# A change to a kernel

A Trainium2 kernel in raw Bass. Each change is traced through the code before it is run; then its result is given, and at the end why.

## The inputs

The reference program's inputs, by name, type and shape:

~~~text
x: float32 [4, 512, 128]
ctx_1024: float32 [4, 32, 128]
mask_Bx1xSxS2_ik1: int32 [4, 1, 512, 32]
g_xattn: float32 [4]
g_ffn: float32 [4]
L0_xattn_Wq: float32 [128, 128]
L0_xattn_bq: float32 [128]
L0_xattn_Wk: float32 [128, 128]
L0_xattn_bk: float32 [128]
L0_xattn_Wv: float32 [128, 128]
L0_xattn_bv: float32 [128]
L0_xattn_Wo: float32 [128, 128]
L0_xattn_bo: float32 [128]
L0_ffn_ln_scale: float32 [128]
L0_ffn_ln_bias: float32 [128]
L0_ffn_gate_w: float32 [8, 128]
L0_ffn_Wg: float32 [8, 128, 256]
L0_ffn_Wu: float32 [8, 128, 256]
L0_ffn_Wd: float32 [8, 256, 128]
L0_ffn_sWg: float32 [128, 256]
L0_ffn_sWu: float32 [128, 256]
L0_ffn_sWd: float32 [256, 128]
L1_xattn_ln1_g: float32 [128]
L1_xattn_ln1_b: float32 [128]
L1_xattn_ln2_g: float32 [128]
L1_xattn_ln2_b: float32 [128]
L1_xattn_Wq: float32 [128, 128]
L1_xattn_Wk: float32 [128, 128]
L1_xattn_Wv: float32 [128, 128]
L1_xattn_Wfc: float32 [128, 128]
L1_ffn_router_w: float32 [128, 8]
L1_ffn_w1: float32 [8, 128, 512]
L1_ffn_w2: float32 [8, 512, 128]
L1_ffn_bias: float32 [1, 1, 128]
L2_xattn_Wv: float32 [8, 8]
L2_xattn_Wk: float32 [8, 8]
L2_xattn_Wq: float32 [8, 8]
L2_xattn_Wout: float32 [128, 128]
L2_xattn_bout: float32 [128]
L2_ffn_router_w: float32 [8, 128]
L2_ffn_expert_bias: float32 [8]
L2_ffn_w1: float32 [8, 256, 128]
L2_ffn_w3: float32 [8, 256, 128]
L2_ffn_w2: float32 [8, 128, 256]
L2_ffn_sw1: float32 [2, 256, 128]
L2_ffn_sw3: float32 [2, 256, 128]
L2_ffn_sw2: float32 [2, 128, 256]
L3_xattn_Wq: float32 [128, 128]
L3_xattn_bq: float32 [128]
L3_xattn_Wv: float32 [128, 128]
L3_xattn_bv: float32 [128]
L3_ffn_Wr: float32 [128, 8]
L3_ffn_W1: float32 [8, 128, 512]
L3_ffn_b1: float32 [8, 512]
L3_ffn_W2: float32 [8, 512, 128]
L3_ffn_b2: float32 [8, 128]
~~~

## The kernel

This version passes the check below. Parts that the changes do not touch are left out, as marked.

~~~python
import concourse.bass as bass
from concourse import mybir
from contextlib import ExitStack
F32 = mybir.dt.float32
BF16 = mybir.dt.bfloat16
I32 = mybir.dt.int32
U32 = mybir.dt.uint32
ALU = mybir.AluOpType
ACT = mybir.ActivationFunctionType
AX = mybir.AxisListType
P = 128
B, S, D, KEYS = 4, 512, 128, 32
# ... lines 13 to 16 left out
HEADS, HD = 16, 8
HC = P // KEYS
NC = HEADS // HC
VW = HC * HD + HC
# ... lines 21 to 37 left out
def flamingo(nc, x_d, ctx_d, mask_d, cols_d, rows_d, attnw_d, small_d, w1_d, w2_d, b1_d, b2_d, out_d):
    ctx = ExitStack()
    with ctx:
# ... lines 41 to 49 left out
        ctxR = sb("ctxR", [P, 2, B, HC, KEYS])
# ... lines 51 to 53 left out
        small = sb("small", [P, 3, HD])
        blockw = sb("blockw", [P, 3, P])
# ... lines 56 to 65 left out
        kblk = sb("kblk", [P, B, HEADS, KEYS])
        vblk = sb("vblk", [P, B, NC, VW])
        v3 = sb("v3", [KEYS, B, D])
# ... lines 69 to 71 left out
        prob = sb("prob", [P, 2, HEADS, KEYS])
        probT = sb("probT", [P, 2, NC, P])
# ... lines 74 to 86 left out
        mx = sb("mx", [P, 2, HEADS])
        rinv = sb("rinv", [P, 2, HEADS])
        maskT = sb("maskT", [KEYS, TOK], BF16)
        every = sb("every", [KEYS, HEADS, KEYS], BF16)
        xfT = sb("xfT", [P, TOK])
        mask_i = xfT[0:KEYS, :].bitcast(I32)
# ... lines 93 to 100 left out
        place = sb("place", [P, GT, 2, E])
# ... lines 102 to 128 left out
        lgs = place[:, :, 0, :]
# ... lines 130 to 132 left out
        headmask = sb("headmask", [P, HEADS])
        chunkmask = sb("chunkmask", [P, HC])
        before = sb("before", [P, P], BF16)
        onesb = sb("onesb", [P, P], BF16)
        ones = sb("ones", [1, P])
# ... lines 138 to 148 left out
        bank = [ctx.enter_context(nc.psum_tensor(f"bank{i}", [P, 512], F32)) for i in range(8)]
        slots = nc.dram_tensor("slots", [E * REGION, ROW], F32, kind="Internal").ap()
        slots1 = nc.dram_tensor("slots1", [SEG * CAP, ROW], F32, kind="Internal").ap()
# ... lines 152 to 158 left out
        WQ = [attnw[:, 0, :], attnw[:, 4, :], blockw[:, 0, :], attnw[:, 9, :]]
        WK = [attnw[:, 1, :], attnw[:, 5, :], blockw[:, 1, :], attnw[:, 10, :]]
        WV = [attnw[:, 2, :], attnw[:, 6, :], blockw[:, 2, :], attnw[:, 10, :]]
        WO = [attnw[:, 3, :], attnw[:, 7, :], attnw[:, 8, :], None]
        SCALE = [HD ** -0.5, HD ** -0.5, D ** -0.5, 1.0]
# ... lines 164 to 169 left out
        ld_heads = sem("ld_heads")
# ... lines 171 to 173 left out
        blk_done = sem("blk_done")
        tg_done = sem("tg_done")
        names = [
            "c_stat", "c_root", "c_norm", "c_t", "c_T", "c_k", "c_kT", "c_v", "c_blk",
# ... lines 178 to 185 left out
            "bo_rows", "t_x", "t_xT", "t_w", "t_h", "t_pre", "t_hid", "t_y", "t_ysb", "t_id", "t_go"]
        Z = {n: sem(n) for n in names}
        scat = [sem(f"scat{l}") for l in range(LAYERS)]
        padded = sem("padded")
        filled = [sem(f"filled{q}") for q in range(RING)]
        put = [sem(f"put{q}") for q in range(RING)]
        back = [sem(f"back{g}") for g in range(NG)]
        out_done = sem("out_done")
        def grown(per_layer, l):
            return sum(per_layer[:l])
        PRE = [TILES[0], 0, TILES[2], 0]
        STAGED = [TILES[0], 0, TILES[2], TILES[3]]
        def tile_base(l, counts=TILES):
            return grown(counts, l)
        def ring_base(l, q, n=RING):
            return 16 * sum(len(range(q, TILES[i], n)) for i in range(l))
        def g_at(l, g):
            return l * NG + g
        def n_at(l, n):
            return l * NTILE + n
# ... lines 206 to 218 stand in the diff
        FIRST_PART = [20, 0, 24, 0]
        AHEAD = [2, 0, 2, 0]
        LATE_AT = [[-10] * 5 + [-9], [], [-12] * 4 + [-11] * 3 + [-6, -5, -4], []]
        def parts_of(l, groups):
            parts = []
            for g in groups:
                parts += [(g, i) for i in range(2 * NSH[l])]
                if g > groups[0]:
                    parts.insert(len(parts) - 2 * NSH[l] + 1, (g - 1, 2 * NSH[l]))
            return parts + [(groups[-1], 2 * NSH[l])] if len(groups) else parts
        def shared_parts(l):
            return parts_of(l, range(AHEAD[l])) if NSH[l] else []
        def late_parts(l):
            return parts_of(l, range(AHEAD[l], NG)) if NSH[l] else []
        def shared_slot(l, g):
            return 2 * (g % 2) if NSH[l] == 1 else 0
        def last_step(l):
            return int(max(AT[l]["place"], AT[l]["scatter"] + 3) + 0.5) + PERIOD[l] * (NG - 1)
        def walk(l, tile, pieces, part=None):
            for s in range(int(min(AT[l].values())) - 1, last_step(l) + 1):
# ... lines 239 to 245 left out
                if part is not None and l and NSH[l - 1]:
                    for at, (g, i) in zip(LATE_AT[l - 1], late_parts(l - 1)):
                        if at == s:
# ... lines 249 to 264 left out
        def steps(tiles, step, engine=None):
# ... lines 266 to 273 left out
        def _(sp):
# ... lines 275 to 279 left out
            sp.dma_start(rows[:], rows_d.to_broadcast([P, 5 * P + 16])).then_inc(ld_small, 16)
# ... lines 281 to 286 left out
            sp.dma_start(slots1.rearrange("(t p) d -> p t d", p=P),
                         zeros[:].unsqueeze(1).to_broadcast([P, SEG * CAP // P, ROW])).then_inc(zero_done, 16)
            for h in range(HEADS):
                sp.dma_start(small[h * HD:(h + 1) * HD], small_d).then_inc(ld_heads, 16)
# ... lines 291 to 293 left out
            for l in range(LAYERS):
                src = slots1 if l == 1 else slots
# ... lines 296 to 306 left out
                def load(s, r):
# ... lines 308 to 311 left out
                    sp.dma_start(xg[:, q, :], src[bass.ds(r, P), :]).then_inc(filled[q], 16)
# ... lines 313 to 331 left out
                if l == 1:
                    sp.dma_start(b1[:], b1_d).then_inc(ld_w[3], 16)
                    sp.dma_start(b2, b2_d.to_broadcast([P, E * D])).then_inc(ld_w[3], 16)
# ... lines 335 to 340 left out
        def _(pool):
            pool.memset(zeros[:], 0.0).then_inc(const, 1)
            pool.memset(ident[:], 0.0)
            pool.memset(headmask[:], 1.0)
# ... lines 345 to 347 left out
            pool.memset(ones[:], 1.0)
# ... lines 349 to 369 left out
            pool.affine_select(out=every[:], in_=every[:], compare_op=ALU.not_equal, fill=1.0, base=0,
                               pattern=[[0, HEADS], [-1, KEYS]], channel_multiplier=1)
            pool.affine_select(out=headmask[:], in_=headmask[:], compare_op=ALU.is_ge, fill=0.0, base=0,
                               pattern=[[-HD, HEADS]], channel_multiplier=1)
            pool.affine_select(out=chunkmask[:], in_=chunkmask[:], compare_op=ALU.is_ge, fill=0.0, base=0,
                               pattern=[[-KEYS, HC]], channel_multiplier=1)
            pool.drain()
            pool.affine_select(out=headmask[:], in_=headmask[:], compare_op=ALU.is_ge, fill=0.0, base=HD - 1,
                               pattern=[[HD, HEADS]], channel_multiplier=-1)
            pool.affine_select(out=chunkmask[:], in_=chunkmask[:], compare_op=ALU.is_ge, fill=0.0, base=KEYS - 1,
                               pattern=[[KEYS, HC]], channel_multiplier=-1)
# ... lines 381 to 414 left out
            def scatter_rows(k, half):
                def scatter(l, g):
# ... lines 417 to 429 left out
                return scatter
            def context(l, g):
                pool.wait_ge(Z["c_stat"], 1)
                roots(GT, GT + 1, Z["c_root"])
            for l in range(LAYERS):
                at = AT[l]
                walk(l, lambda l, s: None, [
                    (at["stats"], GROUPS, root),
                    (at["context"] if l == 0 else 0, (0,) if l == 0 else (), context),
                    (at["stats_r"], GROUPS, root_routed),
                    *[(at["scatter"] + 2 * k + half, GROUPS, scatter_rows(k, half))
                      for k in range(TOPK[l]) for half in range(2)]])
                base = tile_base(l)
                for s in range(TILES[l]):
                    pool.wait_ge(Z["t_ysb"], s + (base + 1))
                    pool.wait_ge(Z["t_id"], s + (base + 1))
                    pool.sem_inc(Z["t_go"], 1)
                    pool.indirect_dma_start(
                        out=result[:, :], out_offset=bass.IndirectOffsetOnAxis(ap=row[:, s % TURN:s % TURN + 1], axis=0),
                        in_=ysb[:, s % RING, :], in_offset=None,
                        bounds_check=2 * TOK - 1, oob_is_err=False).then_inc(put[s % RING], 16)
        @block.tensor
        def _(pe):
# ... lines 453 to 459 stand in the diff
                    pe.wait_ge(Z["c_norm"], 1)
                    pe.transpose(out[:, P:2 * P], ctxn[:], ident[:]).then_inc(Z["c_t"], 1)
                    pe.wait_ge(Z["c_T"], 1)
                    pe.wait_ge(ld_small, 16 * 3)
                    pe.matmul(out[:, 3 * P:3 * P + E], C["ffn_b"].to_broadcast([P, P]), router[0], start=True, stop=True)
                if l == 1:
                    pe.wait_ge(ld_attn, 16)
                if l == 2:
                    pe.wait_ge(blk_done, 1)
                pe.matmul(out[:, 0:P], WK[l], src[:], start=True, stop=True).then_inc(Z["c_k"], 1)
# ... lines 470 to 490 stand in the diff
            def queries(l, g):
                pe.wait_ge(Z["a_xT"], g_at(l, g) + 1)
                if l == g == 0:
                    pe.wait_ge(ld_small, 16 * 3)
                pe.matmul(bank[0][:], WQ[l], xT[:], start=True, stop=True).then_inc(Z["a_q"], 1)
            def tile(l, s):
                if l == 3:
                    return
                if 0 <= s - 1 < NTILE:
                    n, N = s - 1, n_at(l, s - 1)
                    pe.wait_ge(Z["a_exp"], N + 1)
                    if N >= 1:
                        pe.wait_ge(Z["a_pT"], N)
                    pt = prob[:, n % 2].rearrange("p (c j) k -> p c (j k)", c=NC)
                    for c in range(NC):
                        last = pe.transpose(bank[4][:, c * P:(c + 1) * P], pt[:, c, :], ident[:])
                    last.then_inc(Z["a_pt"], 1)
                if 0 <= s - 3 < NTILE:
                    n, N = s - 3, n_at(l, s - 3)
                    pe.wait_ge(Z["a_oT"], N + 1)
                    if N >= 1:
                        pe.wait_ge(Z["a_x"], N)
                    if l != 1:
                        if n == 0:
                            pe.wait_ge(Z["bo_rows"], 1 + l // 2)
                        pe.matmul(bank[7][:, 0:P], onesb[:], bo_rows[:, l // 2, :], start=True, stop=False)
                    pe.matmul(bank[7][:, 0:P], oT[:, n % 2, :], WO[l], start=l == 1, stop=True).then_inc(Z["a_pr"], 1)
# ... lines 518 to 525 stand in the diff
                        pe.wait_ge(Z["s_x"], NG)
                    out = bank[2 + n % 2][:]
                    last = pe.matmul(out, qT[:, g % 2, n % GT * P:(n % GT + 1) * P],
                                     kblk[:, g].rearrange("p h k -> p (h k)"), start=True, stop=l != 2)
                    if l == 2:
                        last = pe.matmul(out, maskT[:, n * P:(n + 1) * P], every[:].rearrange("k h i -> k (h i)"),
                                         start=False, stop=True)
                    last.then_inc(Z["a_s"], 1)
                if 0 <= s - 1 < NTILE:
                    n, N = s - 1, n_at(l, s - 1)
                    pe.wait_ge(Z["a_pT"], N + 1)
                    if N >= 1:
                        pe.wait_ge(Z["a_o"], N)
                    for c in range(NC):
                        last = pe.matmul(bank[6][:, c * VW:(c + 1) * VW], probT[:, n % 2, c, :], vblk[:, n // GT, c, :],
                                         start=True, stop=True)
                    last.then_inc(Z["a_pv"], 1)
                if 0 <= s - 2 < NTILE:
                    n, N = s - 2, n_at(l, s - 2)
                    pe.wait_ge(Z["a_o"], N + 1)
                    if N >= 1:
                        pe.wait_ge(Z["a_oT"], N)
                    pe.transpose(bank[5][:, 0:P], o[:, n % 2, :], ident[:]).then_inc(Z["a_ot"], 1)
            def scores3(l, g):
# ... lines 550 to 555 stand in the diff
                                     kT[:, g * KEYS:(g + 1) * KEYS], start=True, stop=True)
                last.then_inc(Z["a_s"], 1)
            def transpose3(l, g):
                pe.wait_ge(Z["a_o"], n_at(3, g) + 1)
                pe.wait_ge(Z["a_pT"], n_at(3, g))
                for t in range(GT):
                    last = pe.transpose(bank[4][0:KEYS, t * P:(t + 1) * P], prob[:, 0, t, :], ident[:])
                last.then_inc(Z["a_pt"], 1)
            def values3(l, g):
                pe.wait_ge(Z["a_pT"], n_at(3, g) + 1)
                pe.wait_ge(Z["a_x"], n_at(3, g))
                for t in range(GT):
                    last = pe.matmul(bank[6][:, t * P:(t + 1) * P], probT[0:KEYS, 0, t, :], v3[:, g, :],
                                     start=True, stop=True)
                last.then_inc(Z["a_pr"], 1)
            def transpose_routed(l, g):
                pe.wait_ge(Z["r_sc"], g_at(l, g) + 1)
                if g_at(l, g) and (l < 3 or g == 0):
                    pe.wait_ge(Z["r_pos"], g_at(l, g))
                elif l == 3:
# ... lines 576 to 579 left out
            def logits(l, g):
# ... lines 581 to 583 left out
                src = xfT[:, g * S:(g + 1) * S]
                w = router[l] if l else router0[:]
                for t in range(GT):
                    last = pe.matmul(bank[BANK_R[l][1]][:, t * E:(t + 1) * E], src[:, t * P:(t + 1) * P], w,
                                     start=True, stop=True)
                last.then_inc(Z["r_lg"], 1)
            def ranks(l, g):
# ... lines 591 to 594 left out
                def add(out, w, counts, n, start=False, stop=False):
                    if l == 1:
                        return pe.matmul(out, w[:], counts.to_broadcast([P, n, 2, E]), start=start, stop=stop)
                    for k in range(TOPK[l]):
                        last = pe.matmul(out, w[:], counts[:, :, k:k + 1, :].to_broadcast([P, n, 2, E]),
                                         start=start and k == 0, stop=stop and k == TOPK[l] - 1)
                    return last
                pe.matmul(out, onesb[:], row_base[l == 1][:].unsqueeze(1).to_broadcast([P, GT, 2, E]), start=True, stop=False)
                for u in range(g):
                    add(out, onesb, gsum[:, u:u + 1], GT)
                for t in range(GT - 1):
                    add(out[:, t + 1:], onesb, picks[:, g, t:t + 1], GT - 1 - t)
                last = add(out, before, picks[:, g], GT, stop=True)
                if g == NG - 1:
                    total = bank[BANK_R[l][2]][:, GT * SEG:(GT + 1) * SEG].rearrange("p (t k e) -> p t k e", t=1, k=2)
                    for u in range(g):
                        add(total, onesb, gsum[:, u:u + 1], 1, start=u == 0)
                    for t in range(GT):
                        last = add(total, onesb, picks[:, g, t:t + 1], 1, stop=t == GT - 1)
                last.then_inc(Z["r_rank"], 1)
            def spread_tables(l):
                if l == 1:
                    return
                n = TILES[l]
                pe.wait_ge(Z["m_diag"], max(1, l))
                pe.matmul(bank[BANK_R[l][2]][:, 0:3 * n].rearrange("p (i n) -> p i n", i=3), onesb[:],
                          diagonals[:, :, 0:n], start=True, stop=True).then_inc(Z["m_row"], 1)
            def shared(l, g, i):
                n = 2 * (NG * grown(NSH, l) + NSH[l] * g) + i
                if i < 2 * NSH[l]:
# ... lines 625 to 631 stand in the diff
                              start=True, stop=True)
                    pe.matmul(bank[4 + c][:], w1[l][:, E + j, (2 + c) * P:(3 + c) * P], xfT[:, g * S:(g + 1) * S],
                              start=True, stop=True).then_inc(Z["s_h"], 1)
                    return
                pe.wait_ge(Z["s_act"], n)
                pe.wait_ge(Z["a_x"], n_at(l, NTILE))
                m = (0 if l == 0 else NG) + g
                if m >= 2:
                    pe.wait_ge(Z["s_x"], m - 1)
                if g >= AHEAD[l]:
                    pe.wait_ge(Z["t_ysb"], tile_base(l + 1))
                h0 = shared_slot(l, g)
                for t in range(GT):
                    for c in range(i):
                        last = pe.matmul(bank[6 + g % 2][:, t * P:(t + 1) * P], hsh[:, h0 + c, t * P:(t + 1) * P],
                                         w2[l][:, E * 2 + c, :], start=c == 0, stop=c == i - 1)
                last.then_inc(Z["s_y"], 1)
            def experts(l):
                base = tile_base(l)
                sbase = tile_base(l, STAGED)
                nf = FC[l]
                w1f = w1[l][:].rearrange("p e n -> p (e n)")
                w2f = w2[l][:].rearrange("p c n -> p (c n)")
                def transpose_x(k):
                    q = k % RING
                    pe.wait_ge(filled[q], 16 * (k // RING + 1) + ring_base(l, q))
                    pe.transpose(bank[k % 2][:, 0:P], xg[:, q, 0:D], ident[:]).then_inc(Z["t_x"], 1)
                def first(k, e):
                    p = k % 2
                    pe.wait_ge(Z["t_xT"], k + (base + 1))
                    if l != 1:
                        pe.wait_ge(Z["t_w"], k + (sbase + 1))
                    weights = w1f[:, e * WIDE:(e + 1) * WIDE] if l == 1 else wide[:, p]
                    for c in range(WIDE // P):
                        last = pe.matmul(bank[2 + p][:, c * P:(c + 1) * P], weights[:, c * P:(c + 1) * P], xgT[:, p, :],
                                         start=True, stop=True)
# ... lines 668 to 675 stand in the diff
                        last = pe.matmul(bank[6 + k % 2][:, 0:D], hid[:, k % 2, c * P:(c + 1) * P],
                                         w2f[:, bass.ds(e * (nf * D) + c * D, D)], start=c == 0, stop=c == nf - 1)
                    last.then_inc(Z["t_y"], 1)
                n = TILES[l]
                def step(k, e):
                    if k < n:
                        transpose_x(k)
                    if 0 <= k - 1 < n:
                        first(k - 1, e[k - 1])
                    if 0 <= k - 2 < n:
                        second(k - 2, e[k - 2])
                steps(n, step, (mybir.EngineType.PE, l))
# ... lines 688 to 696 stand in the diff
                    (at["tokens_r"], GROUPS, transpose_routed),
                    (at["logits"], GROUPS, logits),
                    (at["ranks"], GROUPS, ranks)], shared)
                pe.wait_ge(ld_w[l], 16 * (4 if l == 3 else 2))
                rest_of_parts(l, shared, spread_tables)
                pe.wait_ge(Z["m_tab"], l + 1)
                experts(l)
        @block.scalar
        def _(act):
            act.wait_ge(const, 1)
            def preload(function):
# ... lines 708 to 714 stand in the diff
                    preload(ACT.Exp)
                    act.wait_ge(Z["c_t"], 1)
                    act.copy(ctxT[:], src[:, 0:P])
                    act.activation(ctxTn[:], src[:, P:2 * P], ACT.Identity, bias=C["ln1_b"],
                                       scale=C["ln1_g"])
                    act.drain()
                    for i, keys in enumerate((ctxT, ctxTn)):
                        for b in range(B):
                            last = act.copy(ctxR[:, i, b], keys[:, b * KEYS:(b + 1) * KEYS].unsqueeze(1)
                                            .to_broadcast([P, HC, KEYS]))
                    last.then_inc(Z["c_T"], 1)
                act.wait_ge(Z["c_k"], l + 1)
                if l in (0, 3):
                    act.activation(kT[:], src[:, 0:P], ACT.Identity,
# ... lines 729 to 736 stand in the diff
                                          scale=rstd[:, lo + t:lo + t + 1])
                last.then_inc(done, 1)
            def scale_tokens(l, g):
                act.wait_ge(Z["a_root"], g_at(l, g) + 1)
                if g_at(l, g):
                    act.wait_ge(Z["a_xt"], g_at(l, g))
                scale(lambda t: xn[:, t, :], lambda t: x[:, g * GT + t, :], 0, Z["a_sc"])
            def scale_routed(l, g):
                act.wait_ge(Z["r_root"], g_at(l, g) + 1)
                scale(lambda t: pay[:, 0, g * GT + t, 0:D], lambda t: x[:, g * GT + t, :], GT, Z["r_sc"])
            def copy_tokens(l, g):
                act.wait_ge(Z["a_xt"], g_at(l, g) + 1)
                if g_at(l, g):
                    act.wait_ge(Z["a_q"], g_at(l, g))
                if l == 1:
                    act.activation(xT[:], bank[0][:], ACT.Identity, bias=C["ln2_b"], scale=C["ln2_g"]).then_inc(Z["a_xT"], 1)
                else:
                    act.copy(xT[:], bank[0][:]).then_inc(Z["a_xT"], 1)
            def copy_queries(l, g):
                act.wait_ge(Z["a_q"], g_at(l, g) + 1)
# ... lines 757 to 761 left out
            def tile(l, s):
                if l == 3:
                    return
                if 0 <= s - 1 < NTILE:
                    n, N = s - 1, n_at(l, s - 1)
                    act.wait_ge(Z["a_pt"], N + 1)
                    if N >= 2:
                        act.wait_ge(Z["a_pv"], N - 1)
# ... lines 770 to 773 left out
                if 0 <= s - 2 < NTILE:
                    n, N = s - 2, n_at(l, s - 2)
                    act.wait_ge(Z["a_ot"], N + 1)
                    if N >= 2:
                        act.wait_ge(Z["a_pr"], N - 1)
# ... lines 779 to 782 left out
            def copy3(l, g):
                act.wait_ge(Z["a_pt"], n_at(3, g) + 1)
                act.wait_ge(Z["a_pr"], n_at(3, g))
                act.copy(probT[0:KEYS, 0].rearrange("p t n -> p (t n)"), bank[4][0:KEYS, :]).then_inc(Z["a_pT"], 1)
# ... lines 787 to 813 left out
                    act.wait_ge(Z["t_h"], k + (base + 1))
                    if l in (0, 2):
                        act.activation(pre[:, p, 0:256], bank[2 + p][:, 0:256], ACT.Silu).then_inc(Z["t_pre"], 1)
                        return
                    if k >= 2:
                        act.wait_ge(Z["t_y"], k + (base - 1))
                    if l == 1:
                        act.activation(hid[:, p, :], bank[2 + p][:], ACT.Gelu_apprx_tanh).then_inc(Z["t_hid"], 1)
                        return
                    for c in range(nf):
                        last = act.activation(hid[:, p, c * P:(c + 1) * P], bank[2 + p][:, c * P:(c + 1) * P], ACT.Gelu,
                                              bias=b1[:, bass.ds(e * nf + c, 1)])
                    last.then_inc(Z["t_hid"], 1)
                n = TILES[l]
                def step(k, e):
                    if k < n:
                        copy_x(k)
                    if 0 <= k - 1 < n:
                        function(k - 1, e.get(k - 1))
                steps(n, step, (mybir.EngineType.Activation, l) if l == 3 else None)
# ... lines 834 to 842 stand in the diff
                    (0, three, exp3), (2, three, copy3),
                    (at["scale_r"], GROUPS, scale_routed),
                    (at["tokens_r"], GROUPS, copy_routed)], shared)
                exp_logits(l)
                if l in (1, 3):
                    preload(ACT.Gelu_apprx_tanh if l == 1 else ACT.Gelu)
                rest_of_parts(l, shared)
                if l == 3:
                    act.wait_ge(Z["m_tab"], l + 1)
                    act.wait_ge(ld_w[3], 16 * 4)
                experts(l)
                if l == 1:
                    preload(ACT.Exp)
        @block.vector
        def _(dve):
            dve.wait_ge(const, 2)
            def statistics(g, lo, done):
                dve.drain()
                for t in range(GT):
# ... lines 862 to 885 left out
            def bias_rows(i, name):
                dve.drain()
                dve.tensor_scalar(bo_left[:, 0], rows[:, R[name]:R[name] + P], 1.0 / KEYS, None, ALU.mult)
                dve.drain()
                for c in range(HC - 1):
                    dve.tensor_copy(bo_parts[:, c], bo_left[:, c])
                    dve.drain()
                    if c + 1 < HC - 1:
                        dve.tensor_tensor(bo_left[:, c + 1], bo_left[:, c], bo_parts[:, c], ALU.subtract)
                    if c == 0:
                        last = dve.tensor_scalar(bo_rows[:, i], bo_parts[:, 0], chunkmask[:, 0:1], None, ALU.mult)
                    else:
                        last = dve.scalar_tensor_tensor(bo_rows[:, i], bo_parts[:, c], chunkmask[:, c:c + 1], bo_rows[:, i],
                                                        ALU.mult, ALU.add)
                    if c + 1 < HC - 1:
                        dve.drain()
                last.then_inc(Z["bo_rows"], 1)
            def context(l, g=0):
                if l == 0:
                    dve.wait_ge(ld_ctx, 16)
                    dve.bn_stats(stat[:, GT, :], ctx_sb[:])
                    dve.drain()
                    dve.bn_aggr(mv[:, GT, :], stat[:, GT, :]).then_inc(Z["c_stat"], 1)
                    dve.wait_ge(Z["c_root"], 1)
                    dve.tensor_scalar(ctxn[:], ctx_sb[:], mv[:, GT, 0:1], rstd[:, GT:GT + 1], ALU.subtract,
                                      ALU.mult).then_inc(Z["c_norm"], 1)
                    dve.tensor_copy(vblk[:, :, :, HC * HD:VW].rearrange("p b c j -> p (b c) j"),
                                    chunkmask[:].unsqueeze(1).to_broadcast([P, B * NC, HC]))
                    dve.wait_ge(ld_small, 16 * 3)
# ... lines 915 to 927 stand in the diff
                        dve.tensor_copy(router0_b[:], bank[5][:, 3 * P:3 * P + E])
                    for b in range(B):
                        dve.tensor_tensor(kblk[:, b],
                                          kT[:, b * KEYS:(b + 1) * KEYS].unsqueeze(1).to_broadcast([P, HEADS, KEYS]),
                                          headmask[:].unsqueeze(2).to_broadcast([P, HEADS, KEYS]), ALU.mult)
                    dve.wait_ge(Z["c_v"], l + 1)
# ... lines 934 to 948 stand in the diff
                if 0 <= s - 4 < NTILE:
                    dve.wait_ge(Z["a_pr"], n_at(l, s - 4) + 1)
                    dve.scalar_tensor_tensor(x[:, s - 4, :], bank[7][:, 0:P], tg[:, l:l + 1], x[:, s - 4, :],
                                             ALU.mult, ALU.add).then_inc(Z["a_x"], 1)
                soft, norm = 0 <= s < NTILE, 0 <= s - 2 < NTILE
                if norm:
                    p, M = (s - 2) % 2, n_at(l, s - 2)
                    dve.wait_ge(Z["a_pv"], M + 1)
                    pv = bank[6][:, 0:NC * VW].rearrange("p (c w) -> p c w", c=NC)
                    dve.reciprocal(rinv[:, p, :].rearrange("p (c j) -> p c j", c=NC), pv[:, :, HC * HD:VW])
                if soft:
                    N = n_at(l, s)
                    dve.wait_ge(Z["a_s"], N + 1)
                    sc = bank[2 + s % 2][:].rearrange("p (h k) -> p h k", h=HEADS)
                    dve.tensor_reduce(mx[:, s % 2, :], sc, AX.X, ALU.max)
                if soft or norm:
                    dve.drain()
                if norm:
                    if M >= 2:
                        dve.wait_ge(Z["a_ot"], M - 1)
                    dve.tensor_tensor(o[:, p, :].rearrange("p (c j d) -> p c j d", c=NC, j=HC),
                                      pv[:, :, 0:HC * HD].rearrange("p c (j d) -> p c j d", j=HC),
                                      rinv[:, p, :].rearrange("p (c j) -> p c j", c=NC).unsqueeze(3)
                                      .to_broadcast([P, NC, HC, HD]), ALU.mult).then_inc(Z["a_o"], 1)
                if soft:
                    if N >= 2:
                        dve.wait_ge(Z["a_pt"], N - 1)
                    dve.tensor_tensor(prob[:, s % 2], sc, mx[:, s % 2, :].unsqueeze(2).to_broadcast([P, HEADS, KEYS]),
                                      ALU.subtract).then_inc(Z["a_sub"], 1)
            def soft3(l, g):
                dve.wait_ge(Z["a_s"], n_at(3, g) + 1)
                dve.wait_ge(Z["a_pt"], n_at(3, g))
                sc = bank[2][:, 0:GT * KEYS].rearrange("p (t k) -> p t k", t=GT)
                dve.tensor_reduce(mx[:, 0, 0:GT], sc, AX.X, ALU.max)
                dve.drain()
                dve.tensor_tensor(prob[:, 0, 0:GT, :], sc, mx[:, 0, 0:GT].unsqueeze(2).to_broadcast([P, GT, KEYS]),
                                  ALU.subtract).then_inc(Z["a_sub"], 1)
            def norm3(l, g):
# ... lines 987 to 991 left out
                dve.tensor_tensor(prob[:, 0, 0:GT, :], prob[:, 0, 0:GT, :],
                                  rinv[:, 1, 0:GT].unsqueeze(2).to_broadcast([P, GT, KEYS]),
# ... lines 994 to 998 left out
            def pick(l, g):
# ... lines 1000 to 1005 left out
                if l == 2:
                    dve.tensor_tensor(lgs, lg, ebias.unsqueeze(1).to_broadcast([P, GT, E]), ALU.add)
# ... lines 1008 to 1016 left out
                dve.tensor_tensor(picks[:, g], iota_e[:].unsqueeze(1).unsqueeze(1).to_broadcast([P, GT, 2, E]),
                                  topi[:, :, 0:2].unsqueeze(3).to_broadcast([P, GT, 2, E]),
                                  ALU.is_equal).then_inc(Z["r_pick"], 1)
            def place_rows(l, g):
                dve.wait_ge(Z["r_rank"], g_at(l, g) + 1)
                rk = bank[BANK_R[l][2]][:, 0:GT * SEG].rearrange("p (t k e) -> p t k e", t=GT, k=2)
                if l == 1:
                    dve.tensor_tensor(place[:], rk, limit[:].unsqueeze(1).to_broadcast([P, GT, 2, E]), ALU.is_ge)
                    dve.drain()
                    dve.scalar_tensor_tensor(place[:], place[:], float(NOWHERE), rk, ALU.mult, ALU.add)
                    dve.drain()
                    rk = place[:]
                dve.tensor_tensor(place[:], rk, picks[:, g], ALU.mult)
                with nc.allow_low_precision(reason="counts up to 4, and whole numbers below 2 ** 24"):
# ... lines 1031 to 1033 left out
                    dve.tensor_reduce(pos[:, g * GT:(g + 1) * GT, :], place[:], AX.X, ALU.add).then_inc(Z["r_pos"], 1)
            def weights(l):
# ... lines 1036 to 1045 left out
                dve.tensor_tensor(wts[:], ex[:, :, 0:2], over[:].unsqueeze(2).to_broadcast([P, NTILE, 2]), ALU.mult)
                dve.drain()
                if l == 0:
# ... lines 1049 to 1054 left out
                    dve.tensor_tensor(wts[:], wts[:], over[:].unsqueeze(2).to_broadcast([P, NTILE, 2]), ALU.mult)
# ... lines 1056 to 1060 left out
            def tables(l):
                dve.tensor_tensor(ex[:], top[:], top[:, :, 0:1].to_broadcast([P, NTILE, 8]),
                                  ALU.subtract).then_inc(Z["r_top"], 1)
                if l == 1:
# ... lines 1065 to 1067 left out
                    dve.tensor_tensor(valid[:, 0:n].rearrange("p (e k j) -> p e k j", e=E, k=2),
                                      count[:].rearrange("p (k e) -> p e k", k=2).unsqueeze(3).to_broadcast([P, E, 2, CAP // P]),
# ... lines 1070 to 1080 left out
                dve.tensor_tensor(cmp1[:], cnt.unsqueeze(2).to_broadcast([P, E, NTILE]),
                                  slot128[:].unsqueeze(1).to_broadcast([P, E, NTILE]), ALU.is_gt)
# ... lines 1083 to 1086 left out
                dve.tensor_tensor(cmp2[:], upper[:], ntil[:].unsqueeze(1).to_broadcast([P, E, E]), ALU.mult)
# ... lines 1088 to 1173 left out
                    if 0 <= k - 2 < n:
                        copy_y(k - 2, e.get(k - 2))
                steps(n, step, (mybir.EngineType.DVE, l) if l != 1 else None)
                weights(l)
            def combine(l, g):
                dve.wait_ge(back[g], 16 * sum(TOPK[:l + 1]))
                dve.drain()
                for k in range(TOPK[l]):
                    for t in range(g * GT, (g + 1) * GT):
                        last = dve.scalar_tensor_tensor(x[:, t, :], pay[:, k, t, 0:D], wts[:, t, k:k + 1], x[:, t, :],
                                                        ALU.mult, ALU.add)
                    dve.drain()
                if l == 1:
                    xs = x[:, g * GT:(g + 1) * GT]
                    dve.tensor_tensor(xs, xs, brow[:].unsqueeze(1).to_broadcast([P, GT, D]), ALU.add)
                    dve.drain()
                if l == LAYERS - 1:
                    last.then_inc(Z["x_done"], 1)
            def combine_last(l, g):
                combine(l - 1, g)
# ... lines 1194 to 1205 stand in the diff
                    (at["place"], GROUPS, place_rows)], shared)
                if l == 3:
                    dve.wait_ge(ld_w[3], 16 * 4)
                tables(l)
                rest_of_parts(l, shared)
                experts(l)
            for g in range(NG):
                combine(LAYERS - 1, g)
def kernel(**inputs):
    import numpy as np
    import concourse.bacc as bacc
    from concourse.bass_utils import run_bass_kernel_spmd
    a = {k: np.asarray(v) for k, v in inputs.items()}
    c = np.ascontiguousarray
    def columns(*names):
        return [a[n].reshape(P, 1) for n in names]
    def wide(*parts):
        return c(np.concatenate(parts, axis=2).transpose(1, 0, 2))
    def tall(w):
        e, f, d = w.shape
# ... lines 1226 to 1236 left out
    small = c(np.stack([a["L2_xattn_Wq"].T, a["L2_xattn_Wk"].T, a["L2_xattn_Wv"].T], axis=1))
    T = lambda w: w.transpose(0, 2, 1)
# ... lines 1239 to 1244 left out
    arrays = {"x": c(a["x"].reshape(TOK, D)), "ctx": c(a["ctx_1024"].reshape(B * KEYS, D)),
              "mask": c(a["mask_Bx1xSxS2_ik1"].reshape(TOK, KEYS).T), "cols": cols, "rows": rows, "attnw": attnw,
              "small": small, **{f"w1_{l}": w1[l] for l in range(LAYERS)}, **{f"w2_{l}": w2[l] for l in range(LAYERS)},
# ... lines 1248 to 1252 left out
    flamingo(nc, h["x"], h["ctx"], h["mask"], h["cols"], h["rows"], h["attnw"], h["small"],
# ... lines 1254 to 1256 left out
~~~

## The check

Each version is built for the chip and then run in the instruction-level simulator with its race detector on. The run must end, and the outputs must be finite and agree with the reference within bounds. A version can fail by a data race, a semaphore race, a deadlock, NaN or inf, wrong values, a read of memory that it has not written, or a refusal by the build. The simulator fills memory that was never written with NaN and refuses most reads of bytes that still belong to an earlier tile.

## Change 1, to the kernel above

~~~diff
--- before.py
+++ after.py
@@ -206,13 +206,14 @@
         PERIOD = [4, 4, 4, 3]
         AT = [dict(combine=-8, stats=-8, scale=-7, tokens=-6, context=-5, queries=-3.5, stats_r=7, scale_r=7,
                    tokens_r=10, logits=10, pick=11, ranks=12, scatter=12,
-                   place=13, next_context=18),
+                   place=13),
               dict(combine=-9, stats=-7.5, scale=-7, tokens=-4, queries=-3, stats_r=7,
-                   scale_r=8, tokens_r=10, logits=10, pick=11, ranks=11, scatter=11, place=12, next_context=18),
+                   scale_r=8, tokens_r=10, logits=10, pick=11, ranks=11, scatter=11, place=12),
               dict(combine=-9, stats=-7, scale=-6, tokens=-5, queries=-4, stats_r=7, scale_r=8, tokens_r=9,
-                   logits=10, pick=11, ranks=12, scatter=12, place=13, next_context=20),
+                   logits=10, pick=11, ranks=12, scatter=12, place=13),
               dict(combine=-11.5, stats=-11.5, scale=-6, tokens=-5, queries=-5, stats_r=4, scale_r=5, tokens_r=7,
                    logits=8, pick=9, ranks=9, place=10, scatter=11)]
+        KEY_BANKS = [(5, 6), (4, 5), (4, 5), (0, 1)]
         BANK_R = [(1, 1, 1), (1, 1, 1), (1, 1, 1), (1, 3, 5)]
         GROUPS = range(NG)
         NSH = [1, 0, 2, 0]
@@ -453,7 +454,7 @@
             pe.wait_ge(const, 2)
             def context(l, g=0):
                 src = ctxTn if l == 1 else ctxT
-                out = bank[5]
+                out, values = bank[KEY_BANKS[l][0]], bank[KEY_BANKS[l][1]]
                 if l == 0:
                     pe.wait_ge(ld_ctx, 16)
                     pe.transpose(out[:, 0:P], ctx_sb[:], ident[:])
@@ -470,21 +471,21 @@
                 if l < 3:
                     for b in range(B):
                         keys = ctxR[:, 1 if l == 1 else 0, b].rearrange("p j k -> p (j k)")
-                        last = pe.matmul(bank[6][:, b * P:(b + 1) * P], keys, WV[l], start=True, stop=l != 0)
+                        last = pe.matmul(values[:, b * P:(b + 1) * P], keys, WV[l], start=True, stop=l != 0)
                         if l == 0:
-                            last = pe.matmul(bank[6][:, b * P:(b + 1) * P], ones[:],
+                            last = pe.matmul(values[:, b * P:(b + 1) * P], ones[:],
                                              rows[0:1, R["bv0"]:R["bv0"] + P], start=False, stop=True)
                 else:
                     for b in range(B):
-                        pe.matmul(bank[6][0:KEYS, b * P:(b + 1) * P], src[:, b * KEYS:(b + 1) * KEYS], WV[l],
+                        pe.matmul(values[0:KEYS, b * P:(b + 1) * P], src[:, b * KEYS:(b + 1) * KEYS], WV[l],
                                   start=True, stop=False)
-                        last = pe.matmul(bank[6][0:KEYS, b * P:(b + 1) * P], ones[:, 0:KEYS],
+                        last = pe.matmul(values[0:KEYS, b * P:(b + 1) * P], ones[:, 0:KEYS],
                                          rows[0:1, R["bv3"]:R["bv3"] + P], start=False, stop=True)
                 last.then_inc(Z["c_v"], 1)
-            def next_context(l, g):
-                context(l + 1)
             def transpose_tokens(l, g):
                 pe.wait_ge(Z["a_sc"], g_at(l, g) + 1)
+                if l == 3 and g == 0:
+                    pe.wait_ge(Z["c_kT"], 4)
                 for t in range(GT):
                     last = pe.transpose(bank[0][:, t * P:(t + 1) * P], xn[:, t, :], ident[:])
                 last.then_inc(Z["a_xt"], 1)
@@ -518,8 +519,8 @@
                 if 0 <= s + 1 < NTILE:
                     n, N, g = s + 1, n_at(l, s + 1), (s + 1) // GT
                     pe.wait_ge(Z["a_qT"], g_at(l, g) + 1)
-                    if N == 0:
-                        pe.wait_ge(Z["c_blk"], 1)
+                    if n == 0:
+                        pe.wait_ge(Z["c_blk"], l + 1)
                     if N >= 2:
                         pe.wait_ge(Z["a_sub"], N - 1)
                     if n == 0 and l == 1:
@@ -550,6 +551,7 @@
                 pe.wait_ge(Z["a_qT"], g_at(l, g) + 1)
                 pe.wait_ge(Z["a_sub"], n_at(3, g))
                 if g == 0:
+                    pe.wait_ge(Z["c_blk"], 4)
                     pe.wait_ge(Z["s_x"], 2 * NG)
                 for t in range(GT):
                     last = pe.matmul(bank[2][:, t * KEYS:(t + 1) * KEYS], qT[:, g % 2, t * P:(t + 1) * P],
@@ -625,7 +627,6 @@
                     j, c = i // 2, i % 2
                     if g == 0 and i == 0:
                         pe.wait_ge(ld_w[l], 32)
-                        pe.wait_ge(Z["c_blk"], l + 2)
                     if n >= 2:
                         pe.wait_ge(Z["s_act"], n - 1)
                     pe.matmul(bank[2 + c][:], w1[l][:, E + j, c * P:(c + 1) * P], xfT[:, g * S:(g + 1) * S],
@@ -668,8 +669,6 @@
                     last.then_inc(Z["t_h"], 1)
                 def second(k, e):
                     pe.wait_ge(Z["t_hid"], k + (base + 1))
-                    if l == 1 and k == 0:
-                        pe.wait_ge(Z["c_blk"], l + 2)
                     if k >= 2:
                         pe.wait_ge(Z["t_ysb"], k + (base - 1))
                     for c in range(nf):
@@ -688,9 +687,10 @@
             for l in range(LAYERS):
                 three = GROUPS if l == 3 else ()
                 at = AT[l]
+                if l:
+                    context(l)
                 walk(l, tile, [
                     (at["context"] if l == 0 else 0, (0,) if l == 0 else (), context),
-                    (at["next_context"] if l < 3 else 0, (0,) if l < 3 else (), next_context),
                     (at["tokens"], GROUPS, transpose_tokens),
                     (at["queries"], GROUPS, queries),
                     (0, three, scores3), (2, three, transpose3), (3, three, values3),
@@ -708,7 +708,7 @@
                 act.activation(unused[:], zeros[:, 0:1], function)
                 act.drain()
             def context(l, g=0):
-                src = bank[5]
+                src = bank[KEY_BANKS[l][0]]
                 if l == 0:
                     act.wait_ge(ld_small, 16 * 3)
                     act.activation(tg[:], gates, ACT.Tanh).then_inc(tg_done, 1)
@@ -729,8 +729,6 @@
                                    bias=C["bk0" if l == 0 else "bv3"]).then_inc(Z["c_kT"], 1)
                 else:
                     act.copy(kT[:], src[:, 0:P]).then_inc(Z["c_kT"], 1)
-            def next_context(l, g):
-                context(l + 1)
             def scale(dst, src, lo, done):
                 for t in range(GT):
                     last = act.activation(dst(t), src(t), ACT.Identity, bias=shift[:, lo + t:lo + t + 1],
@@ -834,9 +832,10 @@
             for l in range(LAYERS):
                 three = GROUPS if l == 3 else ()
                 at = AT[l]
+                if l:
+                    context(l)
                 walk(l, tile, [
                     (at["context"] if l == 0 else 0, (0,) if l == 0 else (), context),
-                    (at["next_context"] if l < 3 else 0, (0,) if l < 3 else (), next_context),
                     (at["scale"], GROUPS, scale_tokens),
                     (at["tokens"], GROUPS, copy_tokens),
                     (at["queries"], GROUPS, copy_queries),
@@ -915,13 +914,6 @@
                     dve.tensor_scalar(router0[:], router[0], C["ffn_g"], None, ALU.mult)
                     bias_rows(0, "bo0")
                     bias_rows(1, "bo2")
-                if l == 2:
-                    dve.wait_ge(ld_heads, 16 * HEADS)
-                    for i in range(3):
-                        last = dve.tensor_tensor(blockw[:, i, :].rearrange("p (h e) -> p h e", h=HEADS),
-                                                 small[:, i, :].unsqueeze(1).to_broadcast([P, HEADS, HD]),
-                                                 headmask[:].unsqueeze(2).to_broadcast([P, HEADS, HD]), ALU.mult)
-                    last.then_inc(blk_done, 1)
                 if l < 3:
                     dve.wait_ge(Z["c_kT"], l + 1)
                     if l == 0:
@@ -934,15 +926,20 @@
                     for b in range(B):
                         last = dve.tensor_tensor(
                             vblk[:, b, :, 0:HC * HD].rearrange("p c (j d) -> p c j d", j=HC),
-                            bank[6][:, b * P:(b + 1) * P].rearrange("p (c j d) -> p c j d", c=NC, j=HC),
+                            bank[KEY_BANKS[l][1]][:, b * P:(b + 1) * P].rearrange("p (c j d) -> p c j d", c=NC, j=HC),
                             chunkmask[:].unsqueeze(1).unsqueeze(3).to_broadcast([P, NC, HC, HD]), ALU.mult)
                     last.then_inc(Z["c_blk"], 1)
+                    if l == 1:
+                        dve.wait_ge(ld_heads, 16 * HEADS)
+                        for i in range(3):
+                            last = dve.tensor_tensor(blockw[:, i, :].rearrange("p (h e) -> p h e", h=HEADS),
+                                                     small[:, i, :].unsqueeze(1).to_broadcast([P, HEADS, HD]),
+                                                     headmask[:].unsqueeze(2).to_broadcast([P, HEADS, HD]), ALU.mult)
+                        last.then_inc(blk_done, 1)
                 else:
                     dve.wait_ge(Z["c_kT"], l + 1)
                     dve.wait_ge(Z["c_v"], l + 1)
-                    dve.tensor_copy(v3[:].rearrange("p b d -> p (b d)"), bank[6][0:KEYS, :]).then_inc(Z["c_blk"], 1)
-            def next_context(l, g):
-                context(l + 1)
+                    dve.tensor_copy(v3[:].rearrange("p b d -> p (b d)"), bank[KEY_BANKS[3][1]][0:KEYS, :]).then_inc(Z["c_blk"], 1)
             def tile(l, s):
                 if l == 3:
                     return
@@ -1194,12 +1191,13 @@
             for l in range(LAYERS):
                 three = GROUPS if l == 3 else ()
                 at = AT[l]
+                if l:
+                    context(l)
                 walk(l, tile, [
                     (0, three, soft3), (1, three, norm3), (4, three, into_x3),
                     (at["combine"], GROUPS if l else (), combine_last),
                     (at["stats"], GROUPS, stats),
                     (at["context"] if l == 0 else 0, (0,) if l == 0 else (), context),
-                    (at["next_context"] if l < 3 else 0, (0,) if l < 3 else (), next_context),
                     (1, (0,) if l == 0 else (), prepare),
                     (at["stats_r"], GROUPS, stats_routed),
                     (at["pick"], GROUPS, pick),
~~~

### Trace

1. The diff, in order.
   - AT loses `next_context`. `KEY_BANKS` is added: layer 0 uses banks 5/6, layers 1 and 2 use 4/5, layer 3 uses 0/1.
   - PE `context` writes keys to the first bank and values to the second. `transpose_tokens` gains a `c_kT` >= 4 wait at l == 3, g == 0.
   - PE `tile` waits `c_blk` >= l+1 at n == 0, and `scores3` waits `c_blk` >= 4.
   - PE `shared` loses `c_blk` >= l+2 at g == 0, i == 0. PE `second` loses its `c_blk` wait at l == 1.
   - PE, ACT and DVE each call `context(l)` before `walk` for l >= 1.
   - ACT reads the new key bank. DVE reads the new value bank, and `blockw`/`blk_done` move to the end of DVE `context(1)`.

2. Removing `next_context` from AT: does a walk range change? `last_step` uses place and scatter, and the start uses the minimum, which is negative in every layer. For l = 1 the start is int(-9) - 1 = -10. Neither bound uses the removed key.

3. Can the moved `blockw` block hang? PE `context(2)` waits `blk_done` >= 1. DVE increments it inside `context(1)`, after `ld_heads` reaches 256, which 16 loads of 16 provide. DVE reaches this before experts(1), and PE needs it only after experts(1). The reader `WK[2]` gets written data, and no cycle forms here.

4. Do the contexts wait in a circle? For l = 1, PE waits `ld_attn`, writes keys and increments `c_k` to 2. ACT waits `c_k` >= 2, copies `kT` and increments `c_kT` to 2. PE meanwhile issues the values and increments `c_v` to 2. DVE waits `c_kT` >= 2, builds `kblk`, waits `c_v` >= 2, builds `vblk` and increments `c_blk`. Layer 3 follows the same chain. This ends.

5. Are the banks free when `context(1)` starts? Experts use banks 0/1 (`bank[k % 2]`), 2/3 (`bank[2 + p]`) and 6/7 (`bank[6 + k % 2]`). Bank 4 was last used by shared parts of layer 0, and part (1,2) on PE waited `s_act` >= 2*1 + 2 = 4, so all four early parts had been consumed. Bank 5 held the `oT` transposes, whose last `a_oT` PE waited on in `tile`, and shared part c = 1, also covered by `s_act` 4. The first writes of `context(1)` are safe.

6. What writes banks 4 and 5 after `context(1)`? `walk` for l = 1 includes the late parts of layer 0, since `NSH[0]` is 1. `late_parts(0)` covers groups 2 and 3: (2,0), (2,1), (3,0), (2,2), (3,1), (3,2). `LATE_AT[0]` is `[-10] * 5 + [-9]`, so five of these fall on s = -10, the first step of the walk. The `tokens` piece is at -4 and scores start at s + 1 = 0, so no listed PE piece precedes them.

7. Run the first late part, (2,0), on PE. n = 2 * (0 + 1*2) + 0 = 4, j = 0, c = 0. The `g == 0 and i == 0` branch is skipped. The wait is `pe.wait_ge(Z["s_act"], n - 1)`, that is >= 3, already met by the four early parts of step 5. PE then writes all of `bank[2]` and then all of `bank[4]` through `pe.matmul(bank[4 + c][:], ...)`.

8. Does anything order that bank 4 write behind ACT's `act.copy(kT[:], src[:, 0:P])`, with `src = bank[4]`? PE's own stream in `context(1)` after `c_k` holds the four value matmuls and `c_v`, with no wait on `c_kT` or `c_blk`. The `s_act` value 3 dates from the earlier layer 0 parts, before ACT's `context(1)`. The new `c_blk` >= 2 wait stands in `tile` at n == 0, s = -1, nine steps later. So ACT's read of bank 4 and PE's write of bank 4 have no ordering.

9. Bank 5: part (2,1) has n = 5, c = 1, and waits `s_act` >= 4, also already met. It writes all of `bank[5]`. DVE reads `bank[KEY_BANKS[1][1]]`, bank 5, only after `c_kT`, four `kblk` products of 512 elements and `c_v`. PE can arrive well before. Only (3,0), n = 6, waits `s_act` >= 5, which must come from a late part. The access here is a TensorE write against a VectorE read on one bank and the same quadrants. The Trainium skill's PSUM page says such a pair must be guarded by a semaphore per bank and quadrant, that the hardware does not arbitrate, and that a collision corrupts the reader.

10. Did an old line close this? In the old order the keys of layer 1 used banks 5/6 inside walk(0), and `c_blk` >= 2 stood before (0,0), the first shared part. That wait ordered every later shared write, the late ones included. Its removal and the move of the context leave the late parts unguarded.

11. Layer 2: are banks 4/5 reused early? `NSH[1]` is 0, so walk(2) has no late parts. The next writers of bank 4 (`prob` transposes) and bank 5 (`o` transposes) come after the score matmul at n == 0, which waits `c_blk` >= 3. Closed by that line. The removed wait in `second` guarded bank 6, no longer holding keys or values there.

12. Layer 3: keys sit in bank 0 and values in bank 1. Late parts of layer 2 use banks 2 to 7. Bank 0 is rewritten by `transpose_tokens`, guarded by `c_kT` >= 4. Bank 1 is rewritten by `transpose_routed` at step 7, after `scores3` waited `c_blk` >= 4. Experts(2) leave banks 0/1 consumed, since `first` waits `t_xT` through its last tile. Closed.

13. Weighing: steps 3, 4, 11 and 12 close. Steps 8 and 9 do not. Layer 1's key and value banks are overwritten by late shared parts (2,0) and (2,1), whose waits are satisfied before the context begins. This absence of order holds on every schedule. Wrong `vblk` values could follow, but the detector should meet the unordered PSUM accesses first. The forecast is a data race on bank 4 or 5.

Verdict before the run: it fails with a data race (chance of passing: 4 in 100).

### Result

The version failed with a data race.

~~~text
PsumBankConflict: PSUM bank conflict (core 0): Activation READ(bank4) and the earlier PE WRITE(bank4) both use PSUM bank 4, partitions 0-31, and nothing orders them: the earlier instruction is PE instruction #623 and engine Activation is only synchronized with PE instructions through #617.
Prior Instruction I-4474 :  PE Matmult out=[dt.float32@bank4_set:[[512, 128], [1, 512]]] in=[dt.float32@xfT_set+1024:[[2048, 128], [1, 512]], dt.float32@w1_0_set+4352:[[4608, 128], [1, 128]]] start_tensor_calc=True stop_tensor_calc=True tile_size=(128, 128) tile_position=(0, 0)  update:S[s_h]++1
Current Instruction I-8603 : ACT TensorCopy wait:S[c_k]>=2 out=[dt.float32@kT_set:[[128, 128], [1, 128]]] in=[dt.float32@bank4_set:[[512, 128], [1, 128]]]  update:S[c_kT]++1
~~~

## Why change 1 failed

Another version passed the same check. Against the failing version:

~~~diff
--- before.py
+++ after.py
@@ -213,7 +213,7 @@
                    logits=10, pick=11, ranks=12, scatter=12, place=13),
               dict(combine=-11.5, stats=-11.5, scale=-6, tokens=-5, queries=-5, stats_r=4, scale_r=5, tokens_r=7,
                    logits=8, pick=9, ranks=9, place=10, scatter=11)]
-        KEY_BANKS = [(5, 6), (4, 5), (4, 5), (0, 1)]
+        KEY_BANKS = [(5, 6), (0, 1), (0, 1), (0, 1)]
         BANK_R = [(1, 1, 1), (1, 1, 1), (1, 1, 1), (1, 3, 5)]
         GROUPS = range(NG)
         NSH = [1, 0, 2, 0]
@@ -483,9 +483,9 @@
                                          rows[0:1, R["bv3"]:R["bv3"] + P], start=False, stop=True)
                 last.then_inc(Z["c_v"], 1)
             def transpose_tokens(l, g):
+                if l and g == 0:
+                    pe.wait_ge(Z["c_kT"], l + 1)
                 pe.wait_ge(Z["a_sc"], g_at(l, g) + 1)
-                if l == 3 and g == 0:
-                    pe.wait_ge(Z["c_kT"], 4)
                 for t in range(GT):
                     last = pe.transpose(bank[0][:, t * P:(t + 1) * P], xn[:, t, :], ident[:])
                 last.then_inc(Z["a_xt"], 1)
~~~

The message reports Activation reading bank 4 after a PE write that nothing orders. Activation's instruction waits `S[c_k]>=2` and copies bank 4 into `kT`, which is ACT's `act.copy(kT[:], src[:, 0:P])` in `context(1)` with `KEY_BANKS[1] = (4, 5)`. The PE write reads `xfT_set+1024` (g = 2) and `w1_0_set+4352` (8 * 512 + 256, so c = 0). It is late part (2,0) of layer 0, `pe.matmul(bank[4 + c][:], ...)`.

`LATE_AT[0]` puts that part at s = -10, the first step of walk(1), right after PE's `context(1)`. Its only wait is `s_act` >= 3, which the early parts had met. After the key matmul come four value matmuls, then bank 2, then bank 4: #617 plus six is #623, likely the same count as the message's. In the kernel before the change, `c_blk` >= l + 2 stood before part (0,0) and layer 1's keys were consumed before any shared part.

The repair's `KEY_BANKS` moves keys and values to banks 0/1, which no shared part writes. `pe.wait_ge(Z["c_kT"], l + 1)` holds `transpose_tokens` off bank 0. This is a cure. The rule, from the message and the Trainium skill's PSUM page, is that two engines on one bank and quadrant need ordering. A chip can be harmed: nothing keeps the late part from overwriting the keys before ACT has read them, and accesses that overlap in time would collide.

The trace in hindsight. The forecast was right. Steps 7 and 8 decided it: part (2,0) has n = 4, waits only `s_act` >= 3, and writes bank 4 while ACT's key copy is unordered. The message names exactly that pair. Step 12's "Bank 1 is rewritten by `transpose_routed`" rests on left-out lines, since its output bank is not printed. The second pair, part (2,1) writing bank 5 against DVE's `vblk` read in step 9, is not run, because the message stops at bank 4; the passing version does not have it, as layer 1's values sit in bank 1. The result confirms what steps 8 and 10 state without doubt, that nothing orders the late parts behind the new context, for part (2,0) against ACT's key copy.

To carry over. When a block is moved across a layer boundary and its wait is removed, list every deferred writer of its PSUM banks, including parts of the previous layer run at the start of the next walk. For each, check whether its remaining semaphore wait was already met before the moved block began.
